# A change to a kernel

A Trainium2 kernel in raw Bass. Each change is traced through the code before it is run; then its result is given, and at the end why.

## The inputs

From the reference program:

~~~python
kernel_name = 'mk_xattn_ffn_d2_seqx_r8_2a8dde'
~~~

The reference program's inputs, by name, type and shape:

~~~text
x: float32 [2, 512, 128]
ctx_1024: float32 [2, 154, 128]
mask_BxS2_bk0: bool [2, 154]
L0_xattn_Wq: float32 [128, 128]
L0_xattn_bq: float32 [128]
L0_xattn_Wk: float32 [128, 128]
L0_xattn_bk: float32 [128]
L0_xattn_Wv: float32 [128, 128]
L0_xattn_bv: float32 [128]
L0_xattn_Wo: float32 [128, 128]
L0_xattn_bo: float32 [128]
L0_xattn_gamma: float32 [128]
L0_xattn_beta: float32 [128]
L0_ffn_wf: float32 [128, 128]
L0_ffn_uf: float32 [128, 128]
L0_ffn_bf: float32 [128]
L0_ffn_wi: float32 [128, 128]
L0_ffn_ui: float32 [128, 128]
L0_ffn_bi: float32 [128]
L0_ffn_wc: float32 [128, 128]
L0_ffn_uc: float32 [128, 128]
L0_ffn_bc: float32 [128]
L0_ffn_wo: float32 [128, 128]
L0_ffn_uo: float32 [128, 128]
L0_ffn_bo: float32 [128]
L0_ffn_in_c: float32 [128]
L1_xattn_Wq: float32 [128, 128]
L1_xattn_bq: float32 [128]
L1_xattn_Wkv: float32 [128, 256]
L1_xattn_bkv: float32 [256]
L1_xattn_Wo: float32 [128, 128]
L1_xattn_bo: float32 [128]
L1_ffn_Wg: float32 [128, 8]
L1_ffn_bg: float32 [8]
L1_ffn_W1: float32 [8, 128, 256]
L1_ffn_b1: float32 [8, 256]
L1_ffn_W2: float32 [8, 256, 128]
L1_ffn_b2: float32 [8, 128]
~~~

## The kernel

This version passes the check below. Parts that the changes do not touch are left out, as marked.

~~~python
from contextlib import ExitStack
import concourse.bass as bass
from concourse import mybir
P = 128
NB = 2
NJ = 4
T = NJ * P
TK = 154
KB = 32
TKP = P + KB
KR = TK - P
H = 16
HD = P // H
HG = 4
HQ = H // HG
GW = 32
HALVES = ((0, 9), (9, 7))
E = 8
HC = 2
BP = 64
EPS_LN = 1e-5
EPS_DEN = 1e-6
MASKED = -3e38
QK_SCALE = float(HD) ** -0.5
SLOTS = ((0, 0), (0, 1), (1, 0), (1, 1), (0, 2), (2, 0))
ROW_MASK = len(SLOTS) * HD
ROW_MAX = ROW_MASK + 1
ROWS_SCORE = ROW_MASK + 1
ROWS_ALL = ROW_MAX + 3
F32 = mybir.dt.float32
F32R = mybir.dt.float32r
BF16 = mybir.dt.bfloat16
U8 = mybir.dt.uint8
U32 = mybir.dt.uint32
ALU = mybir.AluOpType
ACT = mybir.ActivationFunctionType
AX = mybir.AxisListType
W_CTX = ("k0", "v0", "v1", "k1")
W_FFN = ("wf", "wi", "wc", "uf", "ui", "uc", "wo", "uo")
C_BQ0, C_BF, C_BI, C_BC, C_INC, C_BOF, C_BK1, C_BQ1, C_B1 = 0, 1, 2, 3, 4, 5, 6, 7, 8
N_COLS = C_B1 + E * HC
R_BO0, R_GAMMA, R_BETA, R_BO1, R_BG = 0, P, 2 * P, 3 * P, 4 * P
R_BK0, R_BV0, R_BV1 = R_BG + E, R_BG + E + P, R_BG + E + 2 * P
N_ROWS = R_BV1 + P
LN_X, LN_R, LN_X1, LN_X2, LN_X3 = range(5)
N_LN = 5
NJ_DVE = 2
T_NORM0, T_NORM1, T_NORM2, T_NORM3, T_TURN, T_PROJ, T_IN, T_GATE, T_COMB = range(9)
TAIL_UNITS = {6: T_NORM0, 7: T_NORM1, 8: T_NORM2, 9: T_NORM3, 11: T_TURN, 13: T_PROJ, 16: T_IN, 18: T_GATE}
TAIL_PE = {0: (T_NORM0, T_NORM1), 1: (T_NORM2, T_NORM3), 2: (T_TURN,), 3: (T_PROJ,), 5: (T_IN,), 6: (T_GATE,),
           7: (T_COMB,)}
TAIL_ACT = {2: (T_PROJ,), 5: (T_IN,), 6: (T_GATE,), 7: (T_COMB,)}
TAIL_DVE = {0: (T_NORM0, T_NORM1), 1: (T_NORM2, T_NORM3), 3: (T_PROJ,), 4: (T_IN,), 6: (T_GATE,)}
TAIL_LN = 4
LN_X3_UNIT = 13
SPLIT = (("AP", "AP", "DP", "--", "AD"), ("AP", "--", "DP", "--", "AD"))
LAG = 4
def two_blocks(nc, x, ctxt, mask, w_ctx, w_l0, w_ffn, w_l1, cols, rows, w1, w2, b2, out):
    with ExitStack() as ctx:
        def sb(name, shape, dt=F32):
            return ctx.enter_context(nc.sbuf_tensor(name, shape, dt))
        bank = [ctx.enter_context(nc.psum_tensor(f"bank{i}", [P, 512], F32)) for i in range(8)]
        def sem(name):
            return ctx.enter_context(nc.semaphore(name))
        x_t = sb("x_t", [P, NB, NJ, P])
        ctx_t = sb("ctx_t", [P, NB, TKP])
        ctx_rep = sb("ctx_rep", [P, NB, HG, KB])
        mask_u = sb("mask_u", [1, NB, TKP], U8)
        mask_b = sb("mask_b", [1, NB, TKP], BF16)
        wc_s = sb("wc_s", [P, 4 * P])
        w0_s = sb("w0_s", [P, 2 * P])
        wf_s = sb("wf_s", [P, 8 * P])
        w3_s = sb("w3_s", [P, 2 * P + E])
        col = sb("col", [P, N_COLS])
        row = sb("row", [P, N_ROWS])
        w1_s = sb("w1_s", [P, E, HC * P])
        w2_s = w1_s[:].rearrange("p e (c d) -> p e c d", c=HC)
        w1_h = sb("w1_h", [P, E, HC * P], F32R)
        w1_l = sb("w1_l", [P, E, HC * P], F32R)
        w2_h = sb("w2_h", [P, E, HC, P], F32R)
        w2_l = sb("w2_l", [P, E, HC, P], F32R)
        b2_s = sb("b2_s", [3 * E, P])
        b2_r = sb("b2_r", [3 * E, P])
        b2_part = sb("b2_part", [3 * E, 3, P], BF16)
        pick_e = sb("pick_e", [3 * E, E, P], BF16)
        ident = sb("ident", [P, P])
        ident_b = sb("ident_b", [P, P], BF16)
        ones_b = sb("ones_b", [3, T], BF16)
        ones_f = sb("ones_f", [1, P])
        m_half = sb("m_half", [P, NJ])
        iota_u = sb("iota_u", [P, E], U32)
        iota_f = sb("iota_f", [P, E])
        bq0_1 = sb("bq0_1", [P, 1])
        bq0_neg = sb("bq0_neg", [P, 1])
        gate0 = sb("gate0", [P, 3])
        gate1 = sb("gate1", [P, 3])
        c0_half = sb("c0_half", [P, 1])
        eps_den = sb("eps_den", [P, 1])
        v_done = sb("v_done", [1, 1])
        o_done = sb("o_done", [1, 1])
        stats = sb("stats", [P, N_LN, NB, NJ, 6])
        mv = sb("mv", [P, N_LN, NB, NJ, 2])
        vare = sb("vare", [P, N_LN, NB, NJ])
        rstd = sb("rstd", [P, N_LN, NB, NJ])
        neg_mean = sb("neg_mean", [P, N_LN, NB, NJ])
        mean_rstd = sb("mean_rstd", [P, N_LN, NB, NJ])
        k0 = sb("k0", [P, NB, 2, P])
        k0_b = sb("k0_b", [P, NB, 2, P])
# ... lines 109 to 147 left out
        v1f = k0_e
        v_a = sb("v_a", [P, NB, HQ, HG, HG * GW], F32R)
        v_b = sb("v_b", [P, NB, HQ, HG * GW], F32R)
        nmax = sb("nmax", [P, NB, NJ, H])
        nm_r1 = sb("nm_r1", [P, NB, NJ, H])
        nm_part = [sb(f"nm_part{k}", [P, NB, NJ, 3, n], BF16) for k, (_, n) in enumerate(HALVES)]
        nm_f = [sb(f"nm_f{k}", [3 * n, T], BF16) for k, (_, n) in enumerate(HALVES)]
        NPR = NB * 3
        prob = g_act[:].rearrange("p s g t -> p (s g) t")
        prob_h, prob_l = hid_h, hid_l
        o_ev = ((q_m[:, 0], q_m[:, 1], q_e[:, 0], q_e[:, 1]), (a_f[:, 0], a_f[:, 1], cell[:, 0], cell[:, 1]))
        o_sum = r_t[:].rearrange("p b j d -> p b (j d)").rearrange("p b (q n d) -> p b q n d", q=HQ, d=HD)
        rsum = sb("rsum", [P, NB, HQ, NJ * HG])
        o_t = z_n
        o_f = z_f
# ... lines 163 to 183 left out
        NCB = 3
        comb_b = w1_s[:].rearrange("p e h -> p (e h)")[:, 0:NCB * T].rearrange("p (n t) -> p n t", t=T)
        NH = NPR
# ... lines 187 to 276 left out
        pv_mm = sem("pv_mm")
        o_ev_ready = sem("o_ev_ready")
        o_normed = sem("o_normed")
        o_summed = sem("o_summed")
        o_turned = sem("o_turned")
        o_ready = sem("o_ready")
        o_tr = sem("o_tr")
        o_f_ready = sem("o_f_ready")
        att1_mm = sem("att1_mm")
        x2_bo_ready = sem("x2_bo_ready")
        x3_ready = sem("x3_ready")
        w_hi = sem("w_hi")
        w_lo = sem("w_lo")
        e_ready = sem("e_ready")
        e_tr = sem("e_tr")
        e_f_ready = sem("e_f_ready")
        e_h_ready = sem("e_h_ready")
        e_l_ready = sem("e_l_ready")
        logit_mm = sem("logit_mm")
        gap_ready = sem("gap_ready")
        gap_exp = sem("gap_exp")
        comb_ready = sem("comb_ready")
        comb_tr = sem("comb_tr")
        comb_f_ready = sem("comb_f_ready")
        comb_b_mm = sem("comb_b_mm")
        comb_b_ready = sem("comb_b_ready")
        h1_mm = sem("h1_mm")
        hid_full = sem("hid_full")
        weighted = sem("weighted")
        hid_hi = [sem(f"hid_hi{c}") for c in range(HC)]
        hid_lo_pool = sem("hid_lo_pool")
        hid_lo_dve = sem("hid_lo_dve")
        y_mm = sem("y_mm")
        y_f_ready = sem("y_f_ready")
        y_tr = sem("y_tr")
        res_ready = sem("res_ready")
        stored = sem("stored")
        UPB = H + HQ
        UNITS = [(hq, i) for hq in range(HQ) for i in range(HG + 1)]
        UNITS_ALL = NB * UPB
        RING = (0, 1, 6, 7)
        PV = (4, 5)
        TB = (2, 3)
        XP = ((4, 5), (2, 3))
        GROUPS = [(b, k, j, g, min(3, h0 + n - g)) for b in range(NB) for k, (h0, n) in enumerate(HALVES)
                  for j in range(NJ) for g in range(h0, h0 + n, 3)]
        END = [[sum(v[:2] <= (b, k) for v in GROUPS) for k in range(2)] for b in range(NB)]
        ITEMS = []
        for n in range(END[0][0], len(GROUPS)):
            ITEMS.append(n)
            for b in range(NB):
                for k in range(2):
                    if n + 1 == END[b][k] + 2:
                        ITEMS.append((b, k))
        ITEMS.append((1, 1))
        ALONE = 7
        PER_UNIT = {u: 2 if u % 3 == 2 else 1 for u in range(UNITS_ALL)}
        def items_after(u):
            lo = ALONE + sum(PER_UNIT[v] for v in range(u)) if u >= 0 else 0
            return range(lo, min(len(ITEMS), lo + (PER_UNIT[u] if u >= 0 else ALONE)))
        def bank_of(n):
            return RING[n % 4] if n < END[0][0] else TB[ITEMS.index(n) % 2]
        def hi_by(u):
            return SPLIT[u // UPB][u % UPB % (HG + 1)][0]
        def lo_by(u):
            return SPLIT[u // UPB][u % UPB % (HG + 1)][1]
        def hi_counts(n):
            at = [hi_by(u) for u in range(n)]
            return at.count("A"), at.count("D")
        def p_lo_counts(n):
            at = [lo_by(u) for u in range(n)]
            return at.count("P"), at.count("D")
        def lo_on_pool(e, c):
            return c == 0 or e % 2 == 0
        def lo_counts(n):
            at = [lo_on_pool(v // HC % E, v % HC) for v in range(n)]
            return sum(at), n - sum(at)
        def wait_both(engine, sem_a, sem_b, counts):
            for s_, n in zip((sem_a, sem_b), counts):
                if n:
                    engine.wait_ge(s_, n)
        block = ctx.enter_context(nc.Block())
        @block.sync
        def _(sp):
            for b in range(NB):
                sp.dma_start(x_t[:, b], x[b].rearrange("(p j) d -> p j d", j=NJ)).then_inc(ld_x[b], 16)
            sp.dma_start(row[:], rows.partition_broadcast(P)).then_inc(ld_row, 16)
            sp.dma_start(w0_s[:], w_l0).then_inc(ld_w0, 16)
            sp.dma_start(wf_s[:], w_ffn).then_inc(ld_wf, 16)
            sp.dma_start(w3_s[:], w_l1).then_inc(ld_w3, 16)
            for p in range(3):
                sp.dma_start(b2_s[p * E:(p + 1) * E], b2).then_inc(ld_b2, 16)
            sp.dma_start(w1_s[:], w1.rearrange("e d h -> d e h")).then_inc(ld_w1, 16)
            sp.wait_ge(mask_ready, 1)
            for b in range(NB):
                sp.dma_start(q_stack[BP * b + ROW_MASK:BP * b + ROW_MASK + 1],
                             ones_b[0:1, :].rearrange("p (o t) -> p o t", o=1).broadcast_to([1, H, T]))\
                  .then_inc(q_stacked[b], 16)
                sp.dma_start(k_stack[BP * b + ROW_MAX:BP * b + ROW_MAX + 3],
                             ones_b[:, 0:TKP].rearrange("p (o t) -> p o t", o=1).broadcast_to([3, H, TKP]))\
                  .then_inc(k_stacked[b], 16)
            sp.wait_ge(k_parts, 1)
            for b in range(NB):
                for s, (_, kp) in enumerate(SLOTS):
                    sp.dma_start(k_stack[BP * b + HD * s:BP * b + HD * s + HD], k_part[:, b, kp])\
                      .then_inc(k_stacked[b], 16)
                sp.dma_start(k_stack[BP * b + ROW_MASK:BP * b + ROW_MASK + 1],
                             mask_b[0:1, b:b + 1, :].broadcast_to([1, H, TKP])).then_inc(k_stacked[b], 16)
            for b in range(NB):
                for part in range(3):
# ... lines 387 to 401 left out
        def _(pool):
            steps = [0]
            def link(ins):
                steps[0] += 1
                ins.then_inc(pool_step, 1)
                pool.wait_ge(pool_step, steps[0])
# ... lines 408 to 414 left out
            def rstd_of(n, b):
                k = n * NB + b
                pool.wait_ge(var_ready, k + 1)
                link(pool.tensor_tensor(rstd[:, n, b], vare[:, n, b], m_half[:], ALU.pow))
                pool.tensor_tensor(mean_rstd[:, n, b], neg_mean[:, n, b], rstd[:, n, b], ALU.mult)\
                    .then_inc(rstd_ready, 1)
            def weight_lo(k):
                pool.wait_ge(w_hi, k + 1)
                w, h, lo = (w1_s, w1_h, w1_l) if k < 4 else (w2_s, w2_h, w2_l)
                s = slice(2 * (k % 4), 2 * (k % 4) + 2)
                pool.tensor_tensor(lo[:, s], w[:, s], h[:, s].bitcast(F32), ALU.subtract).then_inc(w_lo, 1)
            def add_rows(dst, src, off, b, done):
                v = row[:, off:off + P].rearrange("p (o d) -> p o d", o=1).broadcast_to([P, NJ, P])
                pool.tensor_tensor(dst[:, b], src[:, b], v, ALU.add).then_inc(done, 1)
# ... lines 429 to 469 left out
            def rows_of(k):
                return ident[0:3 * E, k * E:(k + 1) * E].rearrange("p (e o) -> p e o", o=1)\
                    .broadcast_to([3 * E, E, P])
# ... lines 473 to 481 left out
            def hidden_lo(b, e):
                for c in range(HC):
                    if not lo_on_pool(e, c):
                        continue
                    g = (b * E + e) * HC + c
                    pool.wait_ge(hid_hi[c], b * E + e + 1)
                    if g >= NH:
                        pool.wait_ge(y_mm, (g - NH) // HC + 1)
                    pool.tensor_tensor(hid_l[:, g % NH], hid[:, g % NH], hid_h[:, g % NH].bitcast(F32),
                                       ALU.subtract).then_inc(hid_lo_pool, 1)
            for u in range(UNITS_ALL):
                if u == UPB + LN_X3_UNIT:
                    rstd_of(LN_X3, 0)
                if lo_by(u) != "P":
                    continue
                n_act, n_dve = hi_counts(u + 1)
                if hi_by(u) == "A":
                    pool.wait_ge(prob_hi_act, n_act)
                else:
                    pool.wait_ge(prob_hi_dve, n_dve)
                if u >= NPR:
# ... lines 503 to 512 left out
        def _(act):
# ... lines 514 to 517 left out
            def copy_out(src, dst, ready, n, done):
                act.wait_ge(ready, n)
                nc.scalar.activation(dst, src, ACT.Copy).then_inc(done, 1)
            def weight_hi(k):
                act.wait_ge(ld_w1 if k < 4 else ld_w2, 16)
                w, h = (w1_s, w1_h) if k < 4 else (w2_s, w2_h)
                s = slice(2 * (k % 4), 2 * (k % 4) + 2)
                nc.scalar.activation(h[:, s], w[:, s], ACT.Copy).then_inc(w_hi, 1)
            def values_out(b):
                act.wait_ge(v0_ready, b + 1)
                nc.scalar.activation(v1[:, b, 0], bank[b][:, 2 * P:3 * P], ACT.Copy)
                nc.scalar.activation(v1[:, b, 1], bank[2 + b][:, 2 * P:3 * P], ACT.Copy).then_inc(v1_ready, 1)
            def normalise(n, b, src, dst, ready, first=NJ_DVE):
                act.wait_ge(rstd_ready, n * NB + b + 1)
                for j in range(first, NJ):
                    last = nc.scalar.activation(dst[:, b, j], src(b, j), ACT.Identity,
                                                bias=mean_rstd[:, n, b, j:j + 1], scale=rstd[:, n, b, j:j + 1])
                last.then_inc(ready, 1)
            def key_exp(b):
                act.wait_ge(k0_neg, b + 1)
                nc.scalar.activation(k0_e[:, b], k0_m[:, b], ACT.Exp).then_inc(k0_exp, 1)
            def query_exp(b):
                act.wait_ge(q0_mm, b + 1)
                if b == 0:
                    act.wait_ge(bq0_ready, 1)
                nc.scalar.activation(q_m[:, b], bank[6 + b][:], ACT.Relu, bias=bq0_neg[:], scale=-1.0)\
                  .then_inc(q0_neg, 1)
                act.wait_ge(q0_neg, b + 1)
                nc.scalar.activation(q_e[:, b], q_m[:, b], ACT.Exp, scale=-1.0).then_inc(q0_exp, 1)
            def denominator(b):
                act.wait_ge(kv0_ready, b + 1)
                act.wait_ge(q0_ready, b + 1)
                nc.scalar.activation(den[:, b], q0[:, b], ACT.Identity, bias=eps_den[:],
                                     scale=kv0[:, b, P:P + 1]).then_inc(den_ready, 1)
# ... lines 552 to 581 left out
            for step in range(NB):
                bias = gate0 if step == 0 else gate1
                for g in range(3):
                    if step == 0 and g == 2:
                        copy_out(bank[7][:], z_f[:, 1], z_tr, 2, z_f_ready)
                    act.wait_ge(gates_mm, 3 * step + g + 1)
                    nc.scalar.activation(g_act[:, step, g], bank[3 * step + g][:], ACT.Tanh,
                                         bias=bias[:, g:g + 1], scale=1.0 if g == 2 else 0.5).then_inc(gates_act, 1)
            for b in range(NB):
                act.wait_ge(h_mm, b + 1)
# ... lines 592 to 598 left out
            def max_out(b, k):
                n = 3 * HALVES[k][1]
                if b == 1:
                    act.wait_ge(nm_stacked[0][k], 16)
                src = bank[TB[ITEMS.index((b, k)) % 2]]
                copy_out(src[0:n, 0:T // 2].bitcast(BF16), nm_f[k][:], nm_tr, 2 * b + k + 1, nm_f_ready)
            def exps(u):
                act.wait_ge(st_mm, u + 1)
                if u >= NPR:
                    if hi_by(u - NPR) == "-":
                        act.wait_ge(pv_mm, u - NPR + 1)
                    else:
                        wait_both(act, prob_lo_pool, prob_lo_dve, p_lo_counts(u - NPR + 1))
                nc.scalar.activation(prob[:, u % NPR], bank[RING[u % 4]][:], ACT.Exp).then_inc(prob_ready, 1)
            def prob_hi(u):
                if hi_by(u) == "A":
                    act.wait_ge(prob_ready, u + 1)
                    if u >= NPR:
                        act.wait_ge(pv_mm, u - NPR + 1)
                    nc.scalar.activation(prob_h[:, u % NPR], prob[:, u % NPR], ACT.Copy).then_inc(prob_hi_act, 1)
            def group_out(m):
                b, hq = divmod(m, HQ)
                act.wait_ge(pv_mm, b * UPB + (hq + 1) * (HG + 1))
                nc.scalar.activation(o_ev[b][hq], bank[PV[m % 2]][:], ACT.Copy).then_inc(o_ev_ready, 1)
            def tail(b, piece):
                first = bank[TB[0]][:]
                if piece == T_PROJ:
                    copy_out(first, o_f[:, b], o_tr, b + 1, o_f_ready)
                elif piece == T_IN:
                    copy_out(first, e_h[:, b], e_tr, b + 1, e_h_ready)
                    nc.scalar.activation(e_f[:, b], first, ACT.Copy).then_inc(e_f_ready, 1)
                elif piece == T_GATE:
                    act.wait_ge(gap_ready, b + 1)
                    nc.scalar.activation(gap_e[:, b], gap[:, b], ACT.Exp).then_inc(gap_exp, 1)
                elif piece == T_COMB:
                    copy_out(bank[TB[0]][0:3 * E, 0:T // 2].bitcast(BF16), comb_f[:, b], comb_tr, b + 1,
                             comb_f_ready)
            def spread_comb(n):
                b = n // E
                act.wait_ge(comb_b_mm, n + 1)
                if n >= NCB:
                    act.wait_ge(weighted, (n - NCB + 1) * HC)
                nc.scalar.activation(comb_b[:, n % NCB], bank[XP[b][1]][:], ACT.Copy).then_inc(comb_b_ready, 1)
            def hidden(n):
                b, e = divmod(n, E)
                for c in range(HC):
                    g = n * HC + c
                    act.wait_ge(h1_mm, g + 1)
                    if g >= NH:
                        act.wait_ge(y_mm, (g - NH) // HC + 1)
                        n_pool, n_dve = lo_counts(g - NH + 1)
                        act.wait_ge(hid_lo_pool, n_pool)
                        if n_dve:
                            act.wait_ge(hid_lo_dve, n_dve)
                    v = e * HC + c
                    nc.scalar.activation(hid[:, g % NH], bank[RING[g % 4]][:], ACT.Relu,
                                         bias=col[:, C_B1 + v:C_B1 + v + 1], scale=1.0).then_inc(hid_full, 1)
            def hidden_hi(n):
                g = n * HC + 1
                act.wait_ge(weighted, g + 1)
                nc.scalar.activation(hid_h[:, g % NH], hid[:, g % NH], ACT.Copy).then_inc(hid_hi[1], 1)
            act.wait_ge(q_stacked[1], 16 * (len(SLOTS) + 1))
            for u in range(-1, UNITS_ALL + LAG + 1):
                if 0 <= u < UNITS_ALL:
                    exps(u)
                if 0 <= u - 1 < UNITS_ALL:
                    prob_hi(u - 1)
                if u < UNITS_ALL:
                    for i in items_after(u):
                        if isinstance(ITEMS[i], tuple):
                            max_out(*ITEMS[i])
                m, late = divmod(u - LAG - 1, HG + 1)
                if late == HG and m >= 0:
                    group_out(m)
                if u - UPB in TAIL_UNITS:
                    tail(0, TAIL_UNITS[u - UPB])
            tail(0, T_COMB)
            for n in range(NB * E + 1):
                if n < NB * E:
                    spread_comb(n)
                    hidden(n)
                if n >= 1:
                    hidden_hi(n - 1)
                for k in TAIL_ACT.get(n, ()):
                    tail(1, k)
                if n == E + 2:
                    copy_out(bank[XP[0][0]][:], y_f[:, 0], y_mm, E, y_f_ready)
            copy_out(bank[XP[1][0]][:], y_f[:, 1], y_mm, NB * E, y_f_ready)
        @block.tensor
        def _(pe):
            def transposes(dst, src, done):
                for j in range(NJ):
                    last = pe.transpose(dst[:, j * P:(j + 1) * P], src[:, j], ident[:])
                last.then_inc(done, 1)
            pe.wait_ge(ld_ctx, 32)
            pe.wait_ge(pad_ready, 1)
            for b in range(NB):
                pe.matmul(bank[b][:, 0:3 * P], ctx_t[:, b, 0:P], wc_s[:, 0:3 * P], start=True, stop=True)\
                  .then_inc(ctx_a_mm, 1)
                if b == 0:
                    pe.wait_ge(ctx_rep_ready, 1)
                pe.matmul(bank[2 + b][:, 0:3 * P], ctx_rep[:, b], wc_s[:, 0:3 * P], start=True, stop=True)\
                  .then_inc(ctx_b_mm, 1)
            pe.wait_ge(consts_ready, 3)
            for b in range(NB):
                pe.wait_ge(a_ready, b + 1)
                pe.wait_ge(a_ready_act, b + 1)
                transposes(bank[6 + b], a_n[:, b], a_tr)
                pe.wait_ge(ld_w0, 16)
                pe.wait_ge(a_f_ready, b + 1)
                pe.matmul(bank[6 + b][:], w0_s[:, 0:P], a_f[:, b], start=True, stop=True).then_inc(q0_mm, 1)
                pe.wait_ge(k0_ready, b + 1)
                pe.wait_ge(v0_ready, b + 1)
                o = bank[4 + b][:, 0:P + 1]
                pe.matmul(o, k0[:, b, 0], v0[:, b, 0], start=True, stop=False)
                pe.matmul(o, k0[0:KR, b, 1], v0[0:KR, b, 1], start=False, stop=True).then_inc(kv0_mm, 1)
            def numerator(b):
                pe.wait_ge(kv0_ready, b + 1)
                pe.wait_ge(q0_ready, b + 1)
                pe.matmul(bank[6 + b][:], kv0[:, b, 0:P], q0[:, b], start=True, stop=True).then_inc(num_mm, 1)
                if b == 0:
                    pe.wait_ge(ones_ready, 1)
                    pe.wait_ge(ld_row, 16)
                for j in range(NJ):
                    o = bank[4 + b][:, j * P:(j + 1) * P]
                    pe.matmul(o, a_f[:, b, j * P:(j + 1) * P], ident[:], start=j == 0, stop=False,
                              skip_group_check=True)
                    pe.matmul(o, ones_f[:], row[0:1, R_BO0:R_BO0 + P], start=False, stop=False,
                              skip_group_check=True)
            def project(b):
                pe.wait_ge(u_ready, b + 1)
                for j in range(NJ):
                    last = pe.matmul(bank[4 + b][:, j * P:(j + 1) * P], u_f[:, b, j * P:(j + 1) * P],
                                     w0_s[:, P:2 * P], start=False, stop=True, skip_group_check=True)
                last.then_inc(att0_mm, 1)
# ... lines 734 to 786 left out
            def scores(n):
                b, _, j, h0, nh = GROUPS[n]
                for i in range(nh):
                    last = pe.matmul(bank[bank_of(n)][:, i * TK:(i + 1) * TK],
                                     q_stack[BP * b:BP * b + ROWS_SCORE, h0 + i, j * P:(j + 1) * P],
                                     k_stack[BP * b:BP * b + ROWS_SCORE, h0 + i, 0:TK], start=True, stop=True)
                last.then_inc(score_mm, 1)
            def max_turn(b, k):
                pe.wait_ge(nm_parts, 2 * b + k + 1)
                nm_ps = bank[TB[ITEMS.index((b, k)) % 2]][0:3 * HALVES[k][1], 0:T // 2].bitcast(BF16)
                for j in range(NJ):
                    last = pe.transpose(nm_ps[:, j * P:(j + 1) * P], nm_part[k][:, b, j], ident_b[:])
                last.then_inc(nm_tr, 1)
            def item(i):
                if i >= 2:
                    before = ITEMS[i - 2]
                    if isinstance(before, tuple):
                        pe.wait_ge(nm_f_ready, 2 * before[0] + before[1] + 1)
                    else:
                        pe.wait_ge(max_taken, before + 1)
                it = ITEMS[i]
                if isinstance(it, tuple):
                    max_turn(*it)
                else:
                    if it == END[0][1]:
                        pe.wait_ge(q_stacked[1], 16 * (len(SLOTS) + 1))
                        pe.wait_ge(k_stacked[1], 16 * (len(SLOTS) + 2))
                    scores(it)
            def st(u):
                b, n = divmod(u, UPB)
                hq, i = UNITS[n]
                pe.wait_ge(nm_stacked[b][0], 16)
                if hq * HG + (i if i < HG else HG - 1) >= HALVES[1][0]:
                    pe.wait_ge(nm_stacked[b][1], 16)
                if u < 4:
                    pe.wait_ge(max_taken, END[0][0])
                else:
                    pe.wait_ge(prob_ready, u - 3)
                o = bank[RING[u % 4]]
                if i < HG:
                    last = pe.matmul(o[:], k_stack[BP * b:BP * b + ROWS_ALL, hq * HG + i, 0:P],
                                     q_stack[BP * b:BP * b + ROWS_ALL, hq * HG + i], start=True, stop=True)
                else:
                    for g in range(HG):
                        last = pe.matmul(o[KB * g:KB * g + KB], k_stack[BP * b:BP * b + ROWS_ALL, hq * HG + g, P:TKP],
                                         q_stack[BP * b:BP * b + ROWS_ALL, hq * HG + g], start=True, stop=True)
                last.then_inc(st_mm, 1)
            def pv(u):
                b, n = divmod(u, UPB)
                hq, i = UNITS[n]
                m = b * HQ + hq
                o = bank[PV[m % 2]]
                if u == 0:
                    pe.wait_ge(v_ready, 1)
                    pe.wait_ge(q_parts, 3 * NB)
                if i == 0 and m >= 2:
                    pe.wait_ge(o_ev_ready, m - 1)
                if hi_by(u) == "-":
                    pe.wait_ge(prob_ready, u + 1)
                    c = slice(GW * i, GW * i + GW)
                    last = pe.matmul(o[c], v_a[:, b, hq, i, c].bitcast(F32), prob[:, u % NPR], start=False, stop=False,
                                     skip_group_check=True)
                else:
                    wait_both(pe, prob_hi_act, prob_hi_dve, hi_counts(u + 1))
                    wait_both(pe, prob_lo_pool, prob_lo_dve, p_lo_counts(u + 1))
                    for part in (prob_h, prob_l):
                        last = pe.matmul(o[:], v_a[:, b, hq, i] if i < HG else v_b[:, b, hq], part[:, u % NPR],
                                         start=i == 0 and part is prob_h, stop=i == HG and part is prob_l,
                                         skip_group_check=True)
                last.then_inc(pv_mm, 1)
            def tail(b, piece):
                first, second = (bank[i] for i in TB)
                if piece <= T_NORM3:
                    hq = piece - T_NORM0
                    pe.wait_ge(o_ev_ready, b * HQ + hq + 1)
                    if b == 0 and hq == 0:
                        pe.wait_ge(max_taken, len(GROUPS))
                        pe.wait_ge(nm_f_ready, 2 * NB)
                    if hq >= 2:
                        pe.wait_ge(o_summed, b * HQ + hq - 1)
                    for j in range(NJ):
                        last = pe.transpose(bank[TB[hq % 2]][:, j * P:(j + 1) * P],
                                            o_ev[b][hq][:, j * P:(j + 1) * P], ident[:])
                    last.then_inc(o_turned, 1)
                elif piece == T_TURN:
                    pe.wait_ge(o_ready, b + 1)
                    transposes(first, o_t[:, b], o_tr)
                elif piece == T_PROJ:
                    pe.wait_ge(o_f_ready, b + 1)
                    for j in range(NJ):
                        last = pe.matmul(second[:, j * P:(j + 1) * P], o_f[:, b, j * P:(j + 1) * P],
                                         w3_s[:, P:2 * P], start=True, stop=True)
                    last.then_inc(att1_mm, 1)
                elif piece == T_IN:
                    pe.wait_ge(e_ready, b + 1)
                    transposes(first, e_n[:, b], e_tr)
                elif piece == T_GATE:
                    pe.wait_ge(e_f_ready, b + 1)
                    for j in range(NJ):
                        last = pe.matmul(second[:, j * E:(j + 1) * E], e_f[:, b, j * P:(j + 1) * P],
                                         w3_s[:, 2 * P:2 * P + E], start=True, stop=True)
                    last.then_inc(logit_mm, 1)
                elif piece == T_COMB:
                    pe.wait_ge(comb_ready, b + 1)
                    pe.wait_ge(e_l_ready, b + 1)
                    comb_ps = first[0:3 * E, 0:T // 2].bitcast(BF16)
                    for j in range(NJ):
                        last = pe.transpose(comb_ps[:, j * P:(j + 1) * P], comb_part[:, b, j], ident_b[:])
                    last.then_inc(comb_tr, 1)
            def comb_spread(n):
                b, e = divmod(n, E)
                if e == 0:
                    pe.wait_ge(comb_f_ready, b + 1)
                else:
                    pe.wait_ge(comb_b_ready, n)
                pe.matmul(bank[XP[b][1]][:], pick_e[:, e], comb_f[:, b], start=True, stop=True)\
                  .then_inc(comb_b_mm, 1)
            def up(n):
                b, e = divmod(n, E)
                if e == 0:
                    pe.wait_ge(e_l_ready, b + 1)
                for c in range(HC):
                    g = n * HC + c
                    if g == 0:
                        pe.wait_ge(prob_ready, UNITS_ALL)
                    if g >= 4:
                        pe.wait_ge(hid_full, g - 3)
                    o = bank[RING[g % 4]][:]
                    wh, wl = w1_h[:, e, c * P:(c + 1) * P], w1_l[:, e, c * P:(c + 1) * P]
                    pe.matmul(o, wh, e_h[:, b], start=True, stop=False)
                    pe.matmul(o, wh, e_l[:, b], start=False, stop=False)
                    pe.matmul(o, wl, e_h[:, b], start=False, stop=True).then_inc(h1_mm, 1)
            def down(n):
                b, e = divmod(n, E)
                y = bank[XP[b][0]][:]
                if e == 0:
                    pe.wait_ge(b2_ready, 1)
                    for k in range(3):
                        pe.matmul(y, b2_part[:, k], comb_f[:, b], start=k == 0, stop=False)
                for c in range(HC):
                    g = n * HC + c
                    pe.wait_ge(hid_hi[c], n + 1)
                    n_pool, n_dve = lo_counts(g + 1)
                    pe.wait_ge(hid_lo_pool, n_pool)
                    if n_dve:
                        pe.wait_ge(hid_lo_dve, n_dve)
                    hh, hl = hid_h[:, g % NH], hid_l[:, g % NH]
                    pe.matmul(y, w2_h[:, e, c], hh, start=False, stop=False)
                    pe.matmul(y, w2_l[:, e, c], hh, start=False, stop=False)
                    last = pe.matmul(y, w2_h[:, e, c], hl, start=False, stop=e == E - 1 and c == HC - 1)
                last.then_inc(y_mm, 1)
            def y_turn(b):
                pe.wait_ge(y_f_ready, b + 1)
                for j in range(NJ):
                    last = pe.transpose(bank[XP[b][1]][:, j * P:(j + 1) * P], y_f[:, b, j * P:(j + 1) * P], ident[:])
                last.then_inc(y_tr, 1)
            pe.wait_ge(q_stacked[0], 16 * (len(SLOTS) + 1))
            pe.wait_ge(k_stacked[0], 16 * (len(SLOTS) + 2))
            pe.wait_ge(x2_ready, NB)
            for n in range(END[0][0]):
                if n >= 4:
                    pe.wait_ge(max_taken, n - 3)
                scores(n)
            for u in range(-1, UNITS_ALL + LAG):
                if 0 <= u < UNITS_ALL:
                    st(u)
                if u >= LAG:
                    pv(u - LAG)
                if u < UNITS_ALL:
                    for i in items_after(u):
                        item(i)
                if u - UPB in TAIL_UNITS:
                    tail(0, TAIL_UNITS[u - UPB])
            tail(0, T_COMB)
            pe.wait_ge(w_lo, 8)
            comb_spread(0)
            for n in range(NB * E + 2):
                if n < NB * E:
                    up(n)
                for k in TAIL_PE.get(n, ()):
                    tail(1, k)
                if n >= 2:
                    down(n - 2)
                if n + 1 < NB * E:
                    comb_spread(n + 1)
                if n == E + 3:
                    y_turn(0)
            y_turn(1)
        @block.vector
        def _(dve):
            steps = [0]
            def link(ins):
                steps[0] += 1
                ins.then_inc(dve_step, 1)
                dve.wait_ge(dve_step, steps[0])
            def ln_stats(n, b, src):
                for j in range(NJ):
                    last = dve.bn_stats(stats[:, n, b, j], src[:, j])
                link(last)
                for j in range(NJ):
                    last = dve.bn_aggr(mv[:, n, b, j], stats[:, n, b, j])
                link(last)
                dve.tensor_scalar(neg_mean[:, n, b], mv[:, n, b, :, 0], -1.0, None, ALU.mult)
                dve.tensor_scalar(vare[:, n, b], mv[:, n, b, :, 1], EPS_LN, None, ALU.add).then_inc(var_ready, 1)
            def ln_apply(n, b, src, dst, tiles=NJ):
                dve.wait_ge(rstd_ready, n * NB + b + 1)
                for j in range(tiles):
                    last = dve.scalar_tensor_tensor(out=dst[:, b, j], in0=src[:, b, j], scalar=mv[:, n, b, j, 0:1],
                                                    in1=rstd[:, n, b, j:j + 1].broadcast_to([P, P]),
                                                    op0=ALU.subtract, op1=ALU.mult)
                return last
            def by_tile(ap):
                return ap.rearrange("p (j d) -> p j d", j=NJ)
            dve.memset(ctx_t[:, :, TK:TKP], 0.0).then_inc(pad_ready, 1)
            dve.memset(eps_den[:], EPS_DEN).then_inc(eps_ready, 1)
            dve.memset(v0[:, :, :, P:P + 1], 1.0)
            dve.memset(ones_b[:], 1.0)
            link(dve.memset(mask_b[:], MASKED))
            link(dve.memset(v_a[:].bitcast(F32), 0.0))
            dve.wait_ge(ld_x[0], 16)
            ln_stats(LN_X, 0, x_t[:, 0])
            dve.wait_ge(ld_ctx, 32)
            for g in range(HG):
                last = dve.tensor_copy(ctx_rep[:, :, g], ctx_t[:, :, P:TKP])
            last.then_inc(ctx_rep_ready, 1)
            dve.wait_ge(ld_x[1], 16)
            ln_stats(LN_X, 1, x_t[:, 1])
# ... lines 1014 to 1025 left out
            def keys_values(b):
                dve.wait_ge(ctx_a_mm, b + 1)
                dve.tensor_tensor(k0_b[:, b, 0], bank[b][:, 0:P], row[:, R_BK0:R_BK0 + P], ALU.add)
                dve.wait_ge(ctx_b_mm, b + 1)
                link(dve.tensor_tensor(k0_b[:, b, 1], bank[2 + b][:, 0:P], row[:, R_BK0:R_BK0 + P], ALU.add))
                dve.tensor_scalar(k0_m[:, b], k0_b[:, b], 0.0, None, ALU.min).then_inc(k0_neg, 1)
                dve.tensor_tensor(v0[:, b, 0, 0:P], bank[b][:, P:2 * P], row[:, R_BV0:R_BV0 + P], ALU.add)
                dve.tensor_tensor(v0[:, b, 1, 0:P], bank[2 + b][:, P:2 * P], row[:, R_BV0:R_BV0 + P],
                                  ALU.add).then_inc(v0_ready, 1)
            def keys_phi(b):
                dve.wait_ge(k0_exp, b + 1)
                dve.scalar_tensor_tensor(out=k0[:, b], in0=k0_b[:, b], scalar=1.0, in1=k0_e[:, b],
                                         op0=ALU.add, op1=ALU.max).then_inc(k0_ready, 1)
            def state(b):
                dve.wait_ge(kv0_mm, b + 1)
                dve.tensor_copy(kv0[:, b], bank[4 + b][:, 0:P + 1]).then_inc(kv0_ready, 1)
            def queries_phi(b):
                dve.wait_ge(q0_exp, b + 1)
                dve.scalar_tensor_tensor(out=q0[:, b], in0=bank[6 + b][:], scalar=bq0_1[:], in1=q_e[:, b],
                                         op0=ALU.add, op1=ALU.max).then_inc(q0_ready, 1)
            def reciprocal(b):
                dve.wait_ge(den_ready, b + 1)
                dve.reciprocal(rden[:, b], den[:, b]).then_inc(rden_ready, 1)
            def quotient(b):
                dve.wait_ge(rden_ready, b + 1)
                dve.wait_ge(num_mm, b + 1)
                dve.tensor_tensor(u_f[:, b], bank[6 + b][:], rden[:, b], ALU.mult).then_inc(u_ready, 1)
# ... lines 1053 to 1097 left out
            for step in range(NB):
                dve.wait_ge(gates_act, 3 * step + 1)
                if step == 0:
                    dve.tensor_scalar(g_f[:, 0], g_act[:, 0, 0], 1.0, c0_half[:], ALU.add, ALU.mult)
                else:
                    dve.scalar_tensor_tensor(out=g_f[:, 1], in0=g_act[:, 1, 0], scalar=1.0, in1=cell[:, 0],
                                             op0=ALU.add, op1=ALU.mult)
                dve.wait_ge(gates_act, 3 * step + 3)
                link(dve.scalar_tensor_tensor(out=g_i[:, step], in0=g_act[:, step, 1], scalar=1.0,
                                              in1=g_act[:, step, 2], op0=ALU.add, op1=ALU.mult))
                dve.scalar_tensor_tensor(out=cell[:, step], in0=g_i[:, step], scalar=0.5 if step == 0 else 1.0,
                                         in1=g_f[:, step], op0=ALU.mult, op1=ALU.add).then_inc(cell_ready, 1)
                dve.wait_ge(cell_ready, step + 1)
# ... lines 1111 to 1127 left out
            def maximum(n):
                b, k, j, h0, nh = GROUPS[n]
                dve.wait_ge(score_mm, n + 1)
                src = bank[bank_of(n)][:, 0:nh * TK]
                dve.tensor_reduce(nmax[:, b, j, h0:h0 + nh], src.rearrange("p (h k) -> p h k", k=TK),
                                  AX.X, ALU.max, negate=True).then_inc(max_taken, 1)
                if n + 1 == END[b][k]:
                    h0, nh = HALVES[k]
                    whole, rest, part = nmax[:, b, :, h0:h0 + nh], nm_r1[:, b, :, h0:h0 + nh], nm_part[k][:, b]
                    dve.wait_ge(max_taken, n + 1)
                    link(dve.tensor_copy(part[:, :, 0], whole))
                    link(dve.tensor_tensor(rest, whole, part[:, :, 0], ALU.subtract))
                    link(dve.tensor_copy(part[:, :, 1], rest))
                    dve.tensor_tensor(part[:, :, 2], rest, part[:, :, 1], ALU.subtract).then_inc(nm_parts, 1)
            def prob_hi(u):
                if hi_by(u) == "D":
                    dve.wait_ge(prob_ready, u + 1)
                    if u >= NPR:
                        dve.wait_ge(pv_mm, u - NPR + 1)
                    dve.tensor_copy(prob_h[:, u % NPR], prob[:, u % NPR]).then_inc(prob_hi_dve, 1)
            def prob_lo(u):
                if lo_by(u) == "D":
                    n_act, n_dve = hi_counts(u + 1)
                    if hi_by(u) == "A":
                        dve.wait_ge(prob_hi_act, n_act)
                    else:
                        dve.wait_ge(prob_hi_dve, n_dve)
                    if u >= NPR:
                        dve.wait_ge(pv_mm, u - NPR + 1)
                    dve.tensor_tensor(prob_l[:, u % NPR], prob[:, u % NPR], prob_h[:, u % NPR].bitcast(F32),
                                      ALU.subtract).then_inc(prob_lo_dve, 1)
            def tail(b, piece):
                first, second = (bank[i] for i in TB)
                if piece <= T_NORM3:
                    hq = piece - T_NORM0
                    dve.wait_ge(o_turned, b * HQ + hq + 1)
                    view = bank[TB[hq % 2]][:].rearrange("p (n c) -> p n c", c=GW)
                    dve.tensor_copy(o_sum[:, b, hq], view[:, :, HD + 1:2 * HD + 1])
                    link(dve.reciprocal(rsum[:, b, hq], view[:, :, HD]))
                    dve.tensor_tensor(o_sum[:, b, hq], view[:, :, 0:HD], o_sum[:, b, hq], ALU.add)\
                       .then_inc(o_summed, 1)
                    dve.wait_ge(o_summed, b * HQ + hq + 1)
                    f = slice(hq * HG * HD, (hq + 1) * HG * HD)
                    dve.tensor_tensor(o_t[:, b, :, f].rearrange("p j (g d) -> p j g d", d=HD),
                                      o_sum[:, b, hq].rearrange("p (j g) d -> p j g d", j=NJ),
                                      rsum[:, b, hq].rearrange("p (j g o) -> p j g o", j=NJ, o=1)
                                      .broadcast_to([P, NJ, HG, HD]), ALU.mult).then_inc(o_normed, 1)
                    if piece == T_NORM3:
                        dve.wait_ge(o_normed, (b + 1) * HQ)
                        dve.memset(o_done[:], 0.0).then_inc(o_ready, 1)
                elif piece == T_PROJ:
                    dve.wait_ge(att1_mm, b + 1)
                    dve.wait_ge(x2_bo_ready, b + 1)
                    dve.tensor_tensor(x3[:, b], by_tile(second[:]), x2_bo[:, b], ALU.add).then_inc(x3_ready, 1)
                    dve.wait_ge(x3_ready, b + 1)
                    ln_stats(LN_X3, b, x3[:, b])
                elif piece == T_IN:
                    ln_apply(LN_X3, b, x3, e_n).then_inc(e_ready, 1)
                elif piece == T_GATE:
                    dve.wait_ge(e_f_ready, b + 1)
                    dve.tensor_tensor(e_l[:, b], first[:], e_h[:, b].bitcast(F32), ALU.subtract)\
# ... lines 1189 to 1199 left out
                        last = dve.max_index(top_i[:, b, j], top_v[:, b, j], logit[:, b, j])
                    link(last)
                    link(dve.tensor_copy(top_f[:, b], top_i[:, b]))
                    iota = iota_f[:].rearrange("p (o e) -> p o e", o=1).broadcast_to([P, NJ, E])
                    def pick(k):
                        return top_f[:, b, :, k:k + 1].broadcast_to([P, NJ, E])
                    def weight(k):
                        return w_top[:, b, k].rearrange("p (j o) -> p j o", o=1).broadcast_to([P, NJ, E])
                    dve.tensor_tensor(hit1[:, b], iota, pick(0), ALU.is_equal)
                    dve.tensor_tensor(hit2[:, b], iota, pick(1), ALU.is_equal)
                    dve.wait_ge(gap_exp, b + 1)
                    link(dve.tensor_scalar(gap_1[:, b], gap_e[:, b], 1.0, None, ALU.add))
                    link(dve.reciprocal(w_top[:, b, 0], gap_1[:, b]))
                    link(dve.tensor_tensor(w_top[:, b, 1], w_top[:, b, 0], gap_e[:, b], ALU.mult))
                    dve.tensor_tensor(hit1w[:, b], hit1[:, b], weight(0), ALU.mult)
                    link(dve.tensor_tensor(hit2w[:, b], hit2[:, b], weight(1), ALU.mult))
                    link(dve.tensor_tensor(comb[:, b], hit1w[:, b], hit2w[:, b], ALU.add))
                    link(dve.tensor_copy(comb_part[:, b, :, 0], comb[:, b]))
                    link(dve.tensor_tensor(comb_r[:, b], comb[:, b], comb_part[:, b, :, 0], ALU.subtract))
                    link(dve.tensor_copy(comb_part[:, b, :, 1], comb_r[:, b]))
                    dve.tensor_tensor(comb_part[:, b, :, 2], comb_r[:, b], comb_part[:, b, :, 1],
                                      ALU.subtract).then_inc(comb_ready, 1)
            def hidden(n):
                for c in range(HC):
                    g = n * HC + c
                    h = hid[:, g % NH]
                    dve.wait_ge(hid_full, g + 1)
                    dve.wait_ge(comb_b_ready, n + 1)
                    dve.tensor_tensor(h, h, comb_b[:, n % NCB], ALU.mult).then_inc(weighted, 1)
                    if c == 0:
                        dve.wait_ge(weighted, g + 1)
                        dve.tensor_copy(hid_h[:, g % NH], h).then_inc(hid_hi[0], 1)
            def hidden_lo(n):
                if not lo_on_pool(n % E, 1):
                    g = n * HC + 1
                    dve.wait_ge(hid_hi[1], n + 1)
                    dve.tensor_tensor(hid_l[:, g % NH], hid[:, g % NH], hid_h[:, g % NH].bitcast(F32),
                                      ALU.subtract).then_inc(hid_lo_dve, 1)
            def finish(b):
                dve.wait_ge(y_tr, b + 1)
                dve.tensor_tensor(res[:, b], by_tile(bank[XP[b][1]][:]), x3[:, b], ALU.add).then_inc(res_ready, 1)
            dve.tensor_copy(iota_f[:], iota_u[:])
            for n in range(END[0][0]):
                maximum(n)
            for u in range(-1, UNITS_ALL + 1):
                if 0 <= u < UNITS_ALL:
                    prob_hi(u)
                if u >= 1:
                    prob_lo(u - 1)
                if u < UNITS_ALL:
                    for i in items_after(u):
                        if not isinstance(ITEMS[i], tuple):
                            maximum(ITEMS[i])
                if u - UPB in TAIL_UNITS:
                    tail(0, TAIL_UNITS[u - UPB])
            for n in range(NB * E + 1):
                if n < NB * E:
                    hidden(n)
                if n >= 1:
                    hidden_lo(n - 1)
                for k in TAIL_DVE.get(n, ()):
                    tail(1, k)
                if n == E + 3:
                    finish(0)
            finish(1)
def kernel(**inputs):
    import numpy as np
    import concourse.bacc as bacc
    from concourse.bass_utils import run_bass_kernel_spmd
    a = {k: np.asarray(v) for k, v in inputs.items()}
    def by_feature(m):
        return m.reshape(m.shape[:-1] + (H, HD)).swapaxes(-1, -2).reshape(m.shape)
    wk1, wv1 = a["L1_xattn_Wkv"][:, :P], a["L1_xattn_Wkv"][:, P:]
    bk1, bv1 = a["L1_xattn_bkv"][:P], a["L1_xattn_bkv"][P:]
    b1 = a["L1_ffn_b1"].reshape(E * HC, P)
    laid = {
        "x": a["x"],
        "ctxt": a["ctx_1024"].transpose(2, 0, 1),
        "mask": a["mask_BxS2_bk0"][None],
        "w_ctx": np.concatenate([a["L0_xattn_Wk"].T, a["L0_xattn_Wv"].T, wv1, by_feature(wk1)], axis=1),
        "w_l0": np.concatenate([a["L0_xattn_Wq"].T, a["L0_xattn_Wo"].T], axis=1),
        "w_ffn": np.concatenate([a["L0_ffn_" + n].T for n in W_FFN], axis=1),
        "w_l1": np.concatenate([by_feature(a["L1_xattn_Wq"]), a["L1_xattn_Wo"], a["L1_ffn_Wg"]], axis=1),
        "cols": np.stack([a["L0_xattn_bq"], a["L0_ffn_bf"], a["L0_ffn_bi"], a["L0_ffn_bc"], a["L0_ffn_in_c"],
                          a["L0_ffn_bo"], by_feature(bk1), by_feature(a["L1_xattn_bq"]), *b1], axis=1),
        "rows": np.concatenate([a["L0_xattn_bo"], a["L0_xattn_gamma"], a["L0_xattn_beta"], a["L1_xattn_bo"],
                                a["L1_ffn_bg"], a["L0_xattn_bk"], a["L0_xattn_bv"], bv1]),
        "w1": a["L1_ffn_W1"],
        "w2": a["L1_ffn_W2"],
        "b2": a["L1_ffn_b2"],
    }
    nc = bacc.Bacc("TRN2", target_bir_lowering=False, num_devices=1)
    arrays, args = {}, []
    for name, v in laid.items():
        v = np.ascontiguousarray(v)
        arrays[f"in_{name}"] = v
        args.append(nc.dram_tensor(f"in_{name}", v.shape, mybir.dt.from_np(v.dtype), kind="ExternalInput").ap())
    args.append(nc.dram_tensor("out_x", (NB, T, P), F32, kind="ExternalOutput").ap())
    two_blocks(nc, *args)
    r = run_bass_kernel_spmd(nc, [arrays], core_ids=[0])
    return r.results[0]["out_x"]
~~~

## The check

Each version is built for the chip and then run in the instruction-level simulator with its race detector on. The run must end, and the outputs must be finite and agree with the reference within bounds. A version can fail by a data race, a semaphore race, a deadlock, NaN or inf, wrong values, a read of memory that it has not written, or a refusal by the build. The simulator fills memory that was never written with NaN and refuses most reads of bytes that still belong to an earlier tile.

## Change 1, to the kernel above

~~~diff
--- before.py
+++ after.py
@@ -46,13 +46,15 @@
 N_LN = 5
 NJ_DVE = 2
 T_NORM0, T_NORM1, T_NORM2, T_NORM3, T_TURN, T_PROJ, T_IN, T_GATE, T_COMB = range(9)
-TAIL_UNITS = {6: T_NORM0, 7: T_NORM1, 8: T_NORM2, 9: T_NORM3, 11: T_TURN, 13: T_PROJ, 16: T_IN, 18: T_GATE}
+UNIT_PE = {1: T_NORM0, 2: T_NORM1, 3: T_NORM2, 4: T_NORM3, 6: T_TURN, 8: T_PROJ, 12: T_IN, 14: T_GATE, 18: T_COMB}
+UNIT_ACT = {7: T_PROJ, 12: T_IN, 14: T_GATE, 19: T_COMB}
+UNIT_DVE = {1: T_NORM0, 2: T_NORM1, 3: T_NORM2, 4: T_NORM3, 8: T_PROJ, 11: T_IN, 14: T_GATE}
 TAIL_PE = {0: (T_NORM0, T_NORM1), 1: (T_NORM2, T_NORM3), 2: (T_TURN,), 3: (T_PROJ,), 5: (T_IN,), 6: (T_GATE,),
            7: (T_COMB,)}
 TAIL_ACT = {2: (T_PROJ,), 5: (T_IN,), 6: (T_GATE,), 7: (T_COMB,)}
 TAIL_DVE = {0: (T_NORM0, T_NORM1), 1: (T_NORM2, T_NORM3), 3: (T_PROJ,), 4: (T_IN,), 6: (T_GATE,)}
 TAIL_LN = 4
-LN_X3_UNIT = 13
+LN_X3_UNIT = 10
 SPLIT = (("AP", "AP", "DP", "--", "AD"), ("AP", "--", "DP", "--", "AD"))
 LAG = 4
 def two_blocks(nc, x, ctxt, mask, w_ctx, w_l0, w_ffn, w_l1, cols, rows, w1, w2, b2, out):
@@ -330,7 +332,7 @@
                         ITEMS.append((b, k))
         ITEMS.append((1, 1))
         ALONE = 7
-        PER_UNIT = {u: 2 if u % 3 == 2 else 1 for u in range(UNITS_ALL)}
+        PER_UNIT = {u: 1 if u % 3 == 2 else 2 for u in range(UNITS_ALL)}
         def items_after(u):
             lo = ALONE + sum(PER_UNIT[v] for v in range(u)) if u >= 0 else 0
             return range(lo, min(len(ITEMS), lo + (PER_UNIT[u] if u >= 0 else ALONE)))
@@ -670,9 +672,8 @@
                 m, late = divmod(u - LAG - 1, HG + 1)
                 if late == HG and m >= 0:
                     group_out(m)
-                if u - UPB in TAIL_UNITS:
-                    tail(0, TAIL_UNITS[u - UPB])
-            tail(0, T_COMB)
+                if u - UPB in UNIT_ACT:
+                    tail(0, UNIT_ACT[u - UPB])
             for n in range(NB * E + 1):
                 if n < NB * E:
                     spread_comb(n)
@@ -897,6 +898,7 @@
                 b, e = divmod(n, E)
                 if e == 0:
                     pe.wait_ge(comb_f_ready, b + 1)
+                    pe.wait_ge(o_ev_ready, NB * HQ)
                 else:
                     pe.wait_ge(comb_b_ready, n)
                 pe.matmul(bank[XP[b][1]][:], pick_e[:, e], comb_f[:, b], start=True, stop=True)\
@@ -955,9 +957,8 @@
                 if u < UNITS_ALL:
                     for i in items_after(u):
                         item(i)
-                if u - UPB in TAIL_UNITS:
-                    tail(0, TAIL_UNITS[u - UPB])
-            tail(0, T_COMB)
+                if u - UPB in UNIT_PE:
+                    tail(0, UNIT_PE[u - UPB])
             pe.wait_ge(w_lo, 8)
             comb_spread(0)
             for n in range(NB * E + 2):
@@ -1250,8 +1251,8 @@
                     for i in items_after(u):
                         if not isinstance(ITEMS[i], tuple):
                             maximum(ITEMS[i])
-                if u - UPB in TAIL_UNITS:
-                    tail(0, TAIL_UNITS[u - UPB])
+                if u - UPB in UNIT_DVE:
+                    tail(0, UNIT_DVE[u - UPB])
             for n in range(NB * E + 1):
                 if n < NB * E:
                     hidden(n)
~~~

### Trace

1. The diff, hunk by hunk.
- Module constants: `UNIT_PE`, `UNIT_ACT`, `UNIT_DVE` replace `TAIL_UNITS`; `LN_X3_UNIT` goes 13 to 10 (Pool, `rstd_ready`).
- `PER_UNIT`: now 2,2,1 items per three units (TB banks 2 and 3, `max_taken`, `nm_f`).
- ACT loop: tail(0) pieces by `UNIT_ACT`, with T_COMB inside the loop.
- `comb_spread`: added `pe.wait_ge(o_ev_ready, NB * HQ)`, bank 5.
- PE loop: `UNIT_PE`, T_COMB inside. DVE loop: `UNIT_DVE`.

2. Item list. UPB = 20, UNITS_ALL = 40, GROUPS = 48, END = [[12,24],[36,48]]. ITEMS has 36 groups and 4 tuples, 40 in all. (0,0) is at index 2, (0,1) at 15, (1,0) at 28, (1,1) at 39. Unit -1 takes 0..6. Then u=0: 7,8; u=1: 9,10; u=2: 11; u=3: 12,13; u=4: 14,15; u=12: 27,28; u=18: 37,38; u=19: 39. The 33 remaining items run out exactly at u=19 and none is dropped. All engines use the same `items_after`.

3. Can the faster items deadlock? `item(i)` waits for item i-2. Of two items in one unit, the second waits for the last item of the unit before, which DVE or ACT reaches no later than that unit. At u=4, `max_turn(0,1)` needs `nm_parts` 2, from maximum(23), item 12, DVE u=3. At u=12, (1,0) needs maximum(35), item 25, u=10. At u=19, (1,1) needs maximum(47), item 38, u=18. ACT reaches `max_out` after exps(u), whose st(u) PE issues before its items. There is no cycle.

4. Are the b=1 scores too early? Group 24 is item 13, at u=3. `if it == END[0][1]` waits for q_stacked[1] at 112 and k_stacked[1] at 128, and ACT itself waits for q_stacked[1] before its loop. The scores read rows 64..112. The maxima occupy rows from 64+49 = 113, which lie outside. `nm_f[k]` is reused only after `act.wait_ge(nm_stacked[0][k], 16)`. The DMAs that raise it are partly left out; their source wait still follows nm_f_ready in item order. st(11), st(20) and st(31) need (0,1), (1,0) and (1,1), turned at u=4, 12 and 19.

5. T_NORM for b=0: PE and DVE at u=21..24. Does it share bank 2 or 3 with an item? NORM0 waits for max_taken 48 and nm_f_ready 4, both produced by u=19. `group_out(m)` is at u = 5m+9: 9, 14, 19, 24. NORM3 at PE u=24 needs o_ev_ready 4. ACT at u=24 runs exps(24), fed by st(24) already issued, then group_out(3), which needs pv_mm 20. pv(19) is at PE u=23. ACT does not depend on PE's NORM3, so this closes. NORM2 and NORM3 wait for o_summed 1 and 2, which also cover the `rsum` reads, since `link` waits there.

6. What could the earlier o_sum (r_t) and o_t (z_n) writes overtake? b=0 pv(17..19) may still run, but reads only v_a, v_b and the prob buffers. Pool's preamble is ordered too: NORM0 follows o_ev_ready 1, which follows pv(0..4), which wait for prob_lo_pool, which Pool raises after its preamble. Some alias definitions are left out; nothing is concluded from them.

7. TURN and PROJ. PE TURN u=26 waits for o_ready 1 (DVE u=24) and writes bank 2. ACT PROJ u=27 copies it. PE PROJ u=28 waits for o_f_ready 1 and writes bank 3, whose NORM3 readers ended before o_ready. DVE PROJ u=28 reads it and gives var_ready 9. Having ACT at 27 while PE is at 28 only puts the producer first.

8. Pool. `rstd_of(LN_X3, 0)` at u=30 waits for var_ready 4*2+0+1 = 9, from DVE u=28. Can Pool's stall block that? PE up to u=28 runs pv up to 24, and Pool low parts through unit 27 are issued before u=30. DVE u=28 needs nothing from Pool units 30 and up. DVE T_IN at u=31 then gets rstd_ready 9. Unit 30 is "AP"; the rstd call precedes its low part, and pv(30) is at PE u=34. No cycle.

9. IN and GATE. PE IN u=32 waits for e_ready 1 and overwrites bank 2, which ACT finished before o_f_ready. ACT IN u=32 writes e_h, e_f. At u=34 PE GATE waits for e_f_ready and writes bank 3, free since x3_ready. ACT u=34 first does group_out(5), needing pv_mm 30, that is pv(29) at PE u=33; then it waits for gap_ready from DVE u=34. DVE units 34 ("AD") and 33 ("--") require nothing in front of its tail. DVE's later wait for gap_exp is met by ACT. The logit and gap lines are partly left out.

10. COMB. PE u=38 waits for comb_ready and e_l_ready, so both readers of bank 2 are done: ACT by e_f_ready, DVE by e_l_ready. ACT u=39 runs exps(39), group_out(6), then waits for comb_tr 1. group_out(6) needs pv_mm 35, and pv(34) is at PE u=38, before COMB. All forward. NORM0 of b=1 into bank 2 comes after comb_spread(0), which waited for comb_f_ready 1.

11. What did the old placement of T_COMB give? It made comb_f_ready 1 come after group_out(7), ACT u=44, which reads `bank[PV[1]]` = bank 5. comb_spread(0) writes `bank[XP[0][1]]` = bank 5. Now comb_f_ready rises at u=39, so alone it would let PE write during the read. The added wait for o_ev_ready 8 = 4*2 is raised by group_out(7) itself. It also covers bank 4, read by group_out(6), before down(0). ACT reaches u=44 without depending on comb_spread: group_out(7) needs pv_mm 40, and pv(39) is at PE u=43. For e==0 of b=1 the value is already 8.

12. Did hid, hid_h or comb_b rely on the old order too? hidden(0) waits for h1_mm 1, from up(0), issued after pv(39). The Trainium skill's TensorE page states that matmuls start and complete in program order, so pv's reads of prob, prob_h and prob_l are over; pv(39) had waited for the last high and low parts. up(0) takes RING banks after prob_ready 40. comb_b overlays w1_s, and `pe.wait_ge(w_lo, 8)` still precedes comb_spread(0). The b2 and y path follows comb_f_ready.

13. Values: same arithmetic, each piece appears once in each engine's map. UNIT_PE has nine pieces, UNIT_ACT the four ACT handles, UNIT_DVE the seven DVE handles. No stale `TAIL_UNITS` use is printed; the left-out lines show none to judge.

14. Weighing. Every moved wait has a producer earlier in its own queue, and every TB overwrite follows its readers. The riskiest access is comb_spread(0) into bank 5 against group_out(7), closed by `pe.wait_ge(o_ev_ready, NB * HQ)`. The remaining doubt is in aliases on left-out lines. The forecast is a pass.

Verdict before the run: it passes the check (chance of passing: 88 in 100).

### Result

The version passed the check.

## Why change 1 passed

A near version failed with a data race:

~~~text
PsumBankConflict: PSUM bank conflict (core 0): Activation READ(bank5) and the earlier PE WRITE(bank5) both use PSUM bank 5, partitions 0-31, and nothing orders them: the earlier instruction is PE instruction #400 and engine Activation is only synchronized with PE instructions through #399.
Prior Instruction I-1715 :  PE Matmult wait:S[comb_f_ready]>=1 out=[dt.float32@bank5_set:[[512, 128], [1, 512]]] in=[dt.bfloat16@k0_set:[[1024, 24], [1, 512]], dt.bfloat16@pick_e_set:[[1024, 24], [1, 128]]] start_tensor_calc=True stop_tensor_calc=True tile_size=(32, 128) tile_position=(0, 0)  update:S[comb_b_mm]++1
[cut]
~~~

From that version to this one:

~~~diff
--- before.py
+++ after.py
@@ -899,4 +899,5 @@
                 if e == 0:
                     pe.wait_ge(comb_f_ready, b + 1)
+                    pe.wait_ge(o_ev_ready, NB * HQ)
                 else:
                     pe.wait_ge(comb_b_ready, n)
~~~

The easiest place to break was bank 5. `group_out(7)` on ACT reads `bank[PV[7 % 2]]`, bank 5, at u = 44. `comb_spread(0)` on PE writes `bank[XP[0][1]]`, also bank 5. Before change 1, `tail(0, T_COMB)` stood after the ACT loop, so `comb_f_ready` 1 came after `group_out(7)` and ordered the two. The change raises it at u = 39, five steps earlier, and it no longer says anything about that read.

The added `pe.wait_ge(o_ev_ready, NB * HQ)` waits for 8, which `group_out(7)` itself raises. That read needs `pv_mm` 40, issued by PE before `comb_spread(0)`, so no cycle arises.

The near version lacks only this line. Its message names a PE Matmult with `wait:S[comb_f_ready]>=1`, reading `pick_e` and writing bank 5: `comb_spread(0)`. The Activation reader's line is cut; it is likely `group_out(7)`.

The rule is that two engines' accesses to one PSUM bank and quadrant must be ordered. It comes from the message and from the Trainium skill's PSUM page, which adds that the chip does not arbitrate. Neither version was run on a chip.

The trace in hindsight. The forecast was right. Step 11 decided it: it found that the moved T_COMB had been ordering bank 5, and that the wait for 8 replaces it.

Step 6 is false in one detail: "b=0 pv(17..19) may still run". PE issues pv(17) at u = 21 before the NORM0 transposes, and matmuls complete in order, so only pv(18) and pv(19) can still run when DVE first writes `o_sum`. Its conclusion stands.

The recounted item indices, `group_out` steps and semaphore values in the other steps agree with the code.

Steps 4, 6 and 9 leaned partly on left-out lines (stacking DMAs, aliases, Pool preamble, logit code). The pass settles those doubts for the simulator.

To carry over. When a step that raises a semaphore is moved earlier in its engine's program, list the other reads on that engine which it used to follow. For each PSUM bank that the waiting engine then overwrites, check that a wait still orders the overwrite after the read.
